# A change to a kernel

A Trainium2 kernel in raw Bass. Each change is traced through the code before it is run; then its result is given, and at the end why.

## The inputs

From the reference program:

~~~python
kernel_name = 'mk_prb_d1_jaxref_r4_178328'
_drawn_inputs = setup_inputs
def setup_inputs(seed: int=0):
    np.random.seed(seed)
    _w = jnp.asarray
    def _L0_attn_setup():
        import jax, jax.numpy as jnp
        import numpy as np
        B, T, C = (64, 64, 256)
        N_HEAD, HEAD_SIZE, KV_RANK = (16, 64, 128)
        BLOCK_SIZE = 64
        key = jax.random.key(seed)
        ks = jax.random.split(key, 5)
        HD = N_HEAD * HEAD_SIZE
        def init(k, shape):
            fan_in = shape[0]
            bound = 1.0 / np.sqrt(fan_in)
            return jax.random.uniform(k, shape, jnp.float32, -bound, bound)
        return {'x': jax.random.normal(ks[0], (B, T, C), jnp.float32), 'w_kv_down': init(ks[1], (C, KV_RANK)), 'w_kv_up': init(ks[2], (KV_RANK, 2 * HD)), 'w_q': init(ks[3], (C, HD)), 'w_out': init(ks[4], (HD, C))}
    _L0_attn_in = _L0_attn_setup()
    def _L0_ffn_setup():
        import jax, jax.numpy as jnp
        import numpy as np
        H = 256
        I = 128
        E = 8
        K = 2
        SI = I * 2
        B, S = (2, 256)
        def _mlp(x, gw, uw, dw):
            return jax.nn.silu(x @ gw.T) * (x @ uw.T) @ dw.T
        key = jax.random.key(seed)
        ks = jax.random.split(key, 9)
        s = 0.02
        return {'x': jax.random.normal(ks[0], (B, S, H), jnp.float32), 'gate_w': jax.random.normal(ks[1], (E, H), jnp.float32) * s, 'lb_bias': jnp.zeros((E,), jnp.float32), 'expert_gate_w': jax.random.normal(ks[2], (E, I, H), jnp.float32) * s, 'expert_up_w': jax.random.normal(ks[3], (E, I, H), jnp.float32) * s, 'expert_down_w': jax.random.normal(ks[4], (E, H, I), jnp.float32) * s, 'shared_gate_w': jax.random.normal(ks[5], (SI, H), jnp.float32) * s, 'shared_up_w': jax.random.normal(ks[6], (SI, H), jnp.float32) * s, 'shared_down_w': jax.random.normal(ks[7], (H, SI), jnp.float32) * s}
    _L0_ffn_in = _L0_ffn_setup()
    _d = {'L0_attn_x': _L0_attn_in['x'], 'L0_attn_w_kv_down': _L0_attn_in['w_kv_down'], 'L0_attn_w_kv_up': _L0_attn_in['w_kv_up'], 'L0_attn_w_q': _L0_attn_in['w_q'], 'L0_attn_w_out': _L0_attn_in['w_out'], 'L0_ffn_gate_w': _L0_ffn_in['gate_w'], 'L0_ffn_lb_bias': _L0_ffn_in['lb_bias'], 'L0_ffn_expert_gate_w': _L0_ffn_in['expert_gate_w'], 'L0_ffn_expert_up_w': _L0_ffn_in['expert_up_w'], 'L0_ffn_expert_down_w': _L0_ffn_in['expert_down_w'], 'L0_ffn_shared_gate_w': _L0_ffn_in['shared_gate_w'], 'L0_ffn_shared_up_w': _L0_ffn_in['shared_up_w'], 'L0_ffn_shared_down_w': _L0_ffn_in['shared_down_w']}
    _x0 = _d['L0_attn_x']
    _d['L0_attn_x'] = jax.random.normal(jax.random.fold_in(jax.random.key(seed), 1), (8, 512, 256), dtype=_x0.dtype)
    del _x0
    return _d
def setup_inputs(seed=0):
    import zlib
    import numpy as np
    out = dict(_drawn_inputs(seed))
    spreads = {'L0_ffn_lb_bias': (0.0, 0.8)}
    factors = {'L0_attn_w_q': 32.606,
     'L0_ffn_gate_w': 7.838,
     'L0_ffn_expert_gate_w': 6.781,
     'L0_ffn_expert_up_w': 6.696,
     'L0_ffn_expert_down_w': 6.707,
     'L0_ffn_shared_gate_w': 3.38,
     'L0_ffn_shared_up_w': 3.345,
     'L0_ffn_shared_down_w': 3.349,
     'L0_attn_w_kv_down': 4.183,
     'L0_attn_w_kv_up': 3.732,
     'L0_attn_w_out': 3.748}
    for name, (base, spread) in spreads.items():
        noise = np.random.default_rng([zlib.crc32(name.encode()), seed]).standard_normal(out[name].shape)
        drawn = base * np.exp(spread * noise) if base else spread * noise
        out[name] = jnp.asarray(drawn.astype(out[name].dtype))
    for name, factor in factors.items():
        out[name] = (out[name] * factor).astype(out[name].dtype)
    return out
~~~

## The kernel

This version passes the check below. Parts that the changes do not touch are left out, as marked.

~~~python
from contextlib import ExitStack
import concourse.bass as bass
from concourse import mybir
F32 = mybir.dt.float32
F32R = mybir.dt.float32r
BF16 = mybir.dt.bfloat16
ALU = mybir.AluOpType
ACT = mybir.ActivationFunctionType
AX = mybir.AxisListType
NBATCH = 8
T = 512
C = 256
NH = 16
NE = 8
NW = NE + 2
EPS = 1e-5
MOE_LAG = 8
PT_AT = [0, 512, 1152, 1024]
PT_Z = 896
PT_W = 1408
P_AT = [0, 128, 384, 768]
class Engines:
    def __init__(self, new_sem):
        self.new_sem = new_sem
        self.lists = {e: [] for e in ("pe", "act", "dve", "pool", "sp")}
        self.sems = {}
# ... lines 27 to 32 stand in the diff
            self.count[name] = 0
        return self.sems[name]
    def wait(self, eng, key):
        name, value = self.done[key]
        if self.seen.get((eng, name), 0) >= value:
            return
        self.seen[eng, name] = value
        sem = self.sems[name]
        self.lists[eng].append(lambda e: e.wait_ge(sem, value))
    def do(self, eng, fn, *needs, mark=None, dma=False):
        for key in needs:
            self.wait(eng, key)
        if mark is None:
            self.lists[eng].append(fn)
            return
        by = 16 if dma else 1
        sem = self.sem(mark[0])
# ... lines 50 to 55 stand in the diff
    ctx = ExitStack()
    with ctx:
        def sb(name, shape, dt=F32):
            return ctx.enter_context(nc.sbuf_tensor(name, shape, dt))
        def pb(name):
            return ctx.enter_context(nc.psum_tensor(name, [128, 512], F32))
        K = Engines(lambda name: ctx.enter_context(nc.semaphore(name)))
        do = K.do
        wqH = sb("wqH", [128, 2, 1024], F32R)
        wqL = sb("wqL", [128, 2, 1024], F32R)
        wkH = sb("wkH", [128, 1024], F32R)
        wkL = sb("wkL", [128, 1024], F32R)
        wvH = sb("wvH", [128, 1024], F32R)
        wvL = sb("wvL", [128, 1024], F32R)
        wdH = sb("wdH", [128, 2, 128], F32R)
        wdL = sb("wdL", [128, 2, 128], F32R)
        woH = sb("woH", [128, 8, 256], F32R)
        woL = sb("woL", [128, 8, 256], F32R)
        wr = sb("wr", [128, 3, 2, 768], F32R)
        xs = sb("xs", [128, 2, 2, 2, 512], F32R)
        lat = sb("lat", [128, 2, 512], F32R)
        vv = sb("vv", [128, 2, 2, 4, 256], F32R)
        qk = sb("qk", [128, 2, 2, 512], F32R)
        stk = sb("stk", [128, 2, 2, 3, 512], F32R)
        pp = sb("pp", [128, 2, 1280])
        ptH = sb("ptH", [128, PT_W], F32R)
        ptL = sb("ptL", [128, PT_W], F32R)
        rb = sb("rb", [128, 512])
        yf = sb("yf", [128, 512])
        yy = sb("yy", [128, 2, 2, 512], F32R)
        acc = sb("acc", [128, 3, 4, 256])
        cb = sb("cb", [128, 2, 512])
        hf = sb("hf", [128, 2, 512])
        hh = sb("hh", [128, 3, 2, 512], F32R)
        ident = sb("ident", [128, 128])
# ... lines 91 to 96 stand in the diff
        mv = sb("mv", [128, 4, 2])
        ve = sb("ve", [128, 4])
        half = sb("half", [128, 4])
        rstd = sb("rstd", [128, 4])
        nmax = sb("nmax", [128, 2, 4])
        rs = sb("rs", [128, 4, 8])
# ... lines 103 to 112 stand in the diff
        block = ctx.enter_context(nc.Block())
        turn = [0]
# ... lines 115 to 125 stand in the diff
            for i, (w, m) in enumerate(terms):
                do("pe", lambda e, o=o, w=w, m=m, i=i: e.matmul(o, w, m, start=(i == 0), stop=(i == len(terms) - 1)),
                   mark=mark if i == len(terms) - 1 else None)
        def three(aH, aL, bH, bL):
            return [(aH, bH), (aH, bL), (aL, bH)]
        def copy(o, i):
            return lambda e: e.activation(o, i, ACT.Copy)
        def sub(o, a, b):
            return lambda e: e.tensor_tensor(o, a, b.bitcast(F32), ALU.subtract)
        do("sp", lambda e: e.dma_start(ident[:, :], consts[:, 0:128]), mark=("id",), dma=True)
# ... lines 136 to 141 stand in the diff
        do("pool", lambda e: e.memset(half[:, :], -0.5), mark=("pcst", "half"))
        do("pool", lambda e: e.memset(ptH[:, PT_Z:PT_Z + 128].bitcast(F32), 0.0), mark=("pcst", "zH"))
        do("pool", lambda e: e.memset(ptL[:, PT_Z:PT_Z + 128].bitcast(F32), 0.0), mark=("pcst", "z"))
        def x_load(b):
            a = acc[:, 1 + b % 2, :, :]
            need = [("xn", b - 2)] if b >= 2 else []
            if b >= 2:
                need.append(("xt", b - 2))
            do("sp", lambda e: e.dma_start(a, x[b].rearrange("(t p) c -> p t c", p=128)), *need,
               mark=(f"xin{b % 2}", b), dma=True)
        x_load(0)
        x_load(1)
        loads = [0]
        def split_weight(oH, oL, src, n):
            i = loads[0]
            loads[0] += 1
            raw = pp[:, i % 2, 0:n]
            do("sp", lambda e: e.dma_start(raw, src), *([("wlo", i - 2)] if i >= 2 else []),
               mark=(f"wraw{i % 2}", i), dma=True)
# ... lines 161 to 167 stand in the diff
                   *([("mv", b - 1, 3)] if b else []), mark=("st", b, t))
            for t in range(4):
                do("dve", lambda e, t=t: e.bn_aggr(mv[:, t, :], st[:, t, :]), ("st", b, t),
                   *([("xn", b - 1), ("ve", b - 1)] if b else []), mark=("mv", b, t))
            do("pool", lambda e: e.tensor_scalar(ve[:, :], mv[:, :, 1], EPS, None, ALU.add),
# ... lines 173 to 225 stand in the diff
        def xs_load(b):
            if b < 2:
                return
            do("sp", lambda e: e.dma_start(xs[:, b % 2, :, :, :].rearrange("p a c n -> p (a c n)").bitcast(F32), xs_d[b]),
               ("xsd", b), ("moe_x", b - 2), ("q", 8 * (b - 1) - 1), mark=(f"xs{b % 2}", b), dma=True)
            K.alias(("xs", b), (f"xs{b % 2}", b))
        def xH(b, c):
            return xs[:, b % 2, 0, c, :]
        def xL(b, c):
            return xs[:, b % 2, 1, c, :]
        def routing():
            step = [0]
            names = {}
            def v(name, n=256):
# ... lines 240 to 300 left out
        K.wait("dve", ("rnk",))
        def split_moe(i):
            raw = cb[:, :, :].rearrange("p a n -> p (a n)")[:, 0:768]
            s = i % 2
            o = hh[:, s, :, :].rearrange("p a n -> p (a n)")
            oH, oL = hh_all[:, 1536 * s:1536 * s + 768], hh_all[:, 1536 * s + 768:1536 * s + 1536]
            do("sp", lambda e: e.dma_start(raw, w_moe[i]), *([("wml", i - 1)] if i else []), mark=("wmr", i), dma=True)
            do("pool", lambda e: e.tensor_copy(oH, raw), ("wmr", i), *([("wmd", i - 2)] if i >= 2 else []),
               mark=("wmh", i))
            do("pool", sub(oL, raw, oH), ("wmh", i), mark=("wml", i))
            do("sp", lambda e: e.dma_start(wm_d[i], hh_all[:, 1536 * s:1536 * s + 1536].bitcast(F32)), ("wml", i),
               mark=(f"wmd{s}", i), dma=True)
            K.alias(("wmd", i), (f"wmd{s}", i))
        hh_all = hh[:, :, :, :].rearrange("p s a n -> p (s a n)")
        def latent(b):
            n, g = bank()
            terms = []
            for c in range(2):
                terms += three(wdH[:, c, :], wdL[:, c, :], xH(b, c), xL(b, c))
# ... lines 320 to 327 stand in the diff
            w = slice(p * 128, p * 128 + 128)
            terms = []
            for c in range(2):
                terms += three(wqH[:, c, w], wqL[:, c, w], xH(b, c), xL(b, c))
# ... lines 332 to 339 stand in the diff
            w = slice(p * 128, p * 128 + 128)
            products(g[:, :], three(wkH[:, w], wkL[:, w], lat[:, 0, :], lat[:, 1, :]), mark=("k", P),
                     needs=[("lat", b), ("w", "k")])
# ... lines 343 to 360 stand in the diff
            w = slice(g4 * 256, g4 * 256 + 256)
            for i in range(2):
                t = slice((2 * half_ + i) * 128, (2 * half_ + i) * 128 + 128)
                products(g[:, i * 256:i * 256 + 256],
                         three(lat[:, 0, t], lat[:, 1, t], wvH[:, w], wvL[:, w]),
                         mark=("vp", Gr, half_, i), needs=[("lat", b), ("w", "v")])
            free = [("PV", 4 * (Gr - 2) + 3)] if Gr >= 2 else []
            oH = vv[:, Gr % 2, 0, 2 * half_:2 * half_ + 2, :]
# ... lines 369 to 376 stand in the diff
            P, h = divmod(n, 2)
            d = stk[:, P % 2, h, :, :]
# ... lines 379 to 393 stand in the diff
                   mark=("S1", n, t))
            if j == 2:
# ... lines 396 to 423 stand in the diff
                    o = bk[:, at + 128 * (t - q0):at + 128 * (t - q0) + 128]
                    do("pe", lambda e, o=o, t=t, kt=kt: e.transpose(
                        o, pp[:, n % 2, P_AT[t] + 128 * kt:P_AT[t] + 128 * kt + 128], ident[:, :]),
                        ("exp", n, t), mark=("T", n, j) if (kt, t) == (tiles[-1][0], 3) else None)
            w = (512, 384, 384)[j]
# ... lines 429 to 443 stand in the diff
                do("pe", lambda e, s=s, t=t: e.transpose(g[:, 128 * t:128 * t + 128], s, ident[:, :]), ("rx", P),
                   mark=("rbp", P) if t == 3 else None)
            do("act", copy(rb[:, :], g[:, :]), ("rbp", P), *([("y", 2 * P - 1)] if P else []), mark=("rb", P))
            freed(n, ("rb", P))
        def attend(n):
            P, h = divmod(n, 2)
# ... lines 450 to 457 stand in the diff
                q0, at, w = (128 * kt, PT_AT[kt], 512 - 128 * kt) if kt < 3 else (256, PT_Z + 0, 256)
                if kt == 2:
                    at = 1152
                if kt == 3:
                    at = 896
# ... lines 463 to 480 stand in the diff
            prev = added.get((b, half_))
            tag = ("add", b, half_, bank_no)
            do("dve", lambda e: e.tensor_tensor(a, a, g[:, :].rearrange("p (t n) -> p t n", t=2), ALU.add),
               need, *([prev] if prev else [("accx", b)]), mark=tag)
# ... lines 485 to 491 stand in the diff
        def out_part(Gr, half_):
            b, g4 = divmod(Gr, 4)
            no, g = bank()
            K.wait("pe", ("yl", 2 * Gr + 1))
            for i in range(2):
                t = slice((2 * half_ + i) * 128, (2 * half_ + i) * 128 + 128)
                terms = []
                for p in range(2):
                    ch = 2 * g4 + p
                    terms += three(yy[:, p, 0, t], yy[:, p, 1, t], woH[:, ch, :], woL[:, ch, :])
                products(g[:, 256 * i:256 * i + 256], terms, mark=("op", Gr, half_, i), needs=[("w", "o")])
            add_part(b, no, g, half_, ("op", Gr, half_, 1))
            if half_:
                K.alias(("outp", Gr), ("op", Gr, 1, 1))
        def ring_load(i):
# ... lines 507 to 511 left out
        cb_last = {}
        def coef_load(b, e_):
# ... lines 514 to 521 left out
            cb_last[b, e_] = i
        def gate_up(b, e_, which):
            i = NW * b + e_
            no, g = bank()
            w = wr[:, i % 3, :, 256 * which:256 * which + 256]
            terms = []
            for c in range(2):
                s = slice(128 * c, 128 * c + 128)
                terms += three(w[:, 0, s], w[:, 1, s], xH(b, c), xL(b, c))
            products(g[:, :], terms, mark=("gu", i, which), needs=[("ring", i), ("xs", b)])
            if e_ == NW - 1 and which:
                K.alias(("moe_x", b), ("gu", i, 1))
            t = hf[:, i % 2, :]
            if which == 0:
# ... lines 536 to 558 stand in the diff
            for t_ in range(2):
                t = slice((2 * half_ + t_) * 128, (2 * half_ + t_) * 128 + 128)
                terms = []
                for i in (i0, i0 + 1):
                    terms += three(hh[:, i % 3, 0, t], hh[:, i % 3, 1, t], wr[:, i % 3, 0, 512:768], wr[:, i % 3, 1, 512:768])
                products(g[:, 256 * t_:256 * t_ + 256], terms, mark=("dn", i0, half_, t_),
                         needs=[("hl", i0), ("hl", i0 + 1)])
            add_part(b, no, g, half_, ("dn", i0, half_, 1))
            if half_:
                K.alias(("down", i0), ("dn", i0, 1, 1))
                K.alias(("down", i0 + 1), ("dn", i0, 1, 1))
        def store(b):
# ... lines 571 to 602 stand in the diff
        for Gr in range(NHT // 4):
# ... lines 604 to 661 stand in the diff
        def _(eng):
            for fn in K.lists["sp"]:
                fn(eng)
        @block.scalar
        def _(eng):
            for fn in K.lists["act"]:
                fn(eng)
        @block.vector
        def _(eng):
            for fn in K.lists["dve"]:
                fn(eng)
        @block.gpsimd
        def _(eng):
            for fn in K.lists["pool"]:
                fn(eng)
        @block.tensor
        def _(eng):
            for fn in K.lists["pe"]:
                fn(eng)
def kernel(**inputs):
# ... lines 682 to 711 left out
    args = [nc.dram_tensor(k, v.shape, mybir.dt.from_np(v.dtype), kind="ExternalInput").ap() for k, v in arrays.items()]
    args.append(nc.dram_tensor("out_0", (NBATCH, T, C), F32, kind="ExternalOutput").ap())
# ... lines 714 to 716 left out
~~~

## The check

Each version is built for the chip and then run in the instruction-level simulator with its race detector on. The run must end, and the outputs must be finite and agree with the reference within bounds. A version can fail by a data race, a semaphore race, a deadlock, NaN or inf, wrong values, a read of memory that it has not written, or a refusal by the build. The simulator fills memory that was never written with NaN and refuses most reads of bytes that still belong to an earlier tile.

## Change 1, to the kernel above

~~~diff
--- before.py
+++ after.py
@@ -27,6 +27,9 @@
         self.count = {}
         self.done = {}
         self.seen = {}
+        self.due = []
+        self.now = 0
+        self.order = 0
     def sem(self, name):
         if name not in self.sems:
             self.sems[name] = self.new_sem("s_" + name)
@@ -50,6 +53,15 @@
         self.count[mark[0]] += by
         self.done[mark] = (mark[0], self.count[mark[0]])
         self.lists[eng].append(lambda e: fn(e).then_inc(sem, by))
+    def later(self, delay, fn):
+        self.order += 1
+        self.due.append((self.now + delay, self.order, fn))
+    def tick(self):
+        self.now += 1
+        ready = sorted((x for x in self.due if x[0] <= self.now), key=lambda x: x[:2])
+        self.due = [x for x in self.due if x[0] > self.now]
+        for _, _, fn in ready:
+            fn()
     def alias(self, key, other):
         self.done[key] = self.done[other]
 def attention_moe_kernel(nc, x, w_q, w_kvd, w_kvu, w_out, gate_w, lb_bias, w_moe, consts, out):
@@ -91,6 +103,8 @@
         identb = sb("identb", [128, 128], BF16)
         maskb = sb("maskb", [128, 256], BF16)
         gw = sb("gw", [128, 2, 8])
+        gwH = sb("gwH", [128, 2, 8], F32R)
+        gwL = sb("gwL", [128, 2, 8], F32R)
         lb = sb("lb", [128, 8])
         ones = sb("ones", [128, 128])
         st = sb("st", [128, 4, 6])
@@ -103,10 +117,7 @@
         rr = sb("rr", [128, 4, 8])
         rx = sb("rx", [128, 512])
         lg = sb("lg", [128, 32, 8])
-        SB = [pb(f"SB{i}") for i in range(3)]
-        PT = [pb(f"PT{i}") for i in range(2)]
-        OB = pb("OB")
-        G = [pb(f"G{i}") for i in range(2)]
+        PS = [pb(f"PS{i}") for i in range(8)]
         xs_d = nc.dram_tensor("xs_scratch", [NBATCH, 128, 2048], F32)
         wm_d = nc.dram_tensor("wm_scratch", [NW, 128, 1536], F32)
         cf_d = nc.dram_tensor("cf_scratch", [2, 128, 128], F32)
@@ -115,11 +126,11 @@
         def bank():
             n = turn[0]
             turn[0] += 1
-            if n >= 2:
-                K.wait("pe", ("gfree", n - 2))
-            return n, G[n % 2]
+            if n >= 8:
+                K.wait("pe", ("free", n - 8))
+            return n, PS[n % 8]
         def freed(n, key):
-            K.alias(("gfree", n), key)
+            K.alias(("free", n), key)
         def products(o, terms, mark=None, needs=()):
             for key in needs:
                 K.wait("pe", key)
@@ -136,6 +147,8 @@
         do("sp", lambda e: e.dma_start(hf[:, 0, 0:256], consts[:, 128:384]), mark=("msk",), dma=True)
         do("sp", lambda e: e.dma_start(gw[:, :, :], gate_w), mark=("gwl",), dma=True)
         do("sp", lambda e: e.dma_start(lb[:, :], lb_bias), mark=("lbl",), dma=True)
+        do("dve", lambda e: e.tensor_copy(gwH[:, :, :], gw[:, :, :]), ("gwl",), mark=("cst", "gwH"))
+        do("dve", sub(gwL[:, :, :], gw[:, :, :], gwH[:, :, :]), ("cst", "gwH"), mark=("cst", "gwL"))
         do("dve", lambda e: e.tensor_copy(identb[:, :], ident[:, :]), ("id",), mark=("cst", "identb"))
         do("dve", lambda e: e.tensor_copy(maskb[:, :], hf[:, 0, 0:256]), ("msk",), mark=("cst", "mask"))
         do("pool", lambda e: e.memset(ones[:, :], 1.0), mark=("pcst", "ones"))
@@ -161,7 +174,7 @@
             do("act", copy(oH, raw), (f"wraw{i % 2}", i), mark=("whi", i))
             do("dve", sub(oL, raw, oH), ("whi", i), (f"wraw{i % 2}", i), mark=("wlo", i))
             return ("wlo", i)
-        def norm(b):
+        def norm_stats(b):
             a = acc[:, 1 + b % 2, :, :]
             for t in range(4):
                 do("dve", lambda e, t=t: e.bn_stats(st[:, t, :], a[:, t, :]), (f"xin{b % 2}", b),
@@ -173,53 +186,64 @@
                ("mv", b, 3), *([("rstd", b - 1)] if b else []), mark=("ve", b))
             do("pool", lambda e: e.tensor_tensor(rstd[:, :], ve[:, :], half[:, :], ALU.pow),
                ("ve", b), ("pcst", "half"), *([("xn", b - 1)] if b else []), mark=("rstd", b))
-            for t in range(4):
-                do("dve", lambda e, t=t: e.tensor_scalar(a[:, t, :], a[:, t, :], mv[:, t, 0:1], rstd[:, t:t + 1],
-                                                         ALU.subtract, ALU.mult),
-                   ("rstd", b), mark=("xn1", b, t))
-            K.alias(("xn", b), ("xn1", b, 3))
+            def scale():
+                for t in range(4):
+                    do("dve", lambda e, t=t: e.tensor_scalar(a[:, t, :], a[:, t, :], mv[:, t, 0:1], rstd[:, t:t + 1],
+                                                             ALU.subtract, ALU.mult),
+                       ("rstd", b), mark=("xn1", b, t))
+                K.alias(("xn", b), ("xn1", b, 3))
+            K.later(4, scale)
+        def xT_parts(b, c):
+            if b < 2:
+                return xs[:, b, 0, c, :], xs[:, b, 1, c, :], []
+            w = wr_flat(b % 2)
+            return (w[:, c * 512:c * 512 + 512], w[:, 1024 + c * 512:1536 + c * 512],
+                    [("xsd", b - 2), ("lgt", b - 2)] if b >= 4 else [])
+        def norm_rows(b, c):
+            a = acc[:, 1 + b % 2, :, :]
             K.wait("pe", ("xn", b))
             K.wait("pe", ("id",))
-            for c in range(2):
-                n, g = bank()
-                for t in range(4):
-                    do("pe", lambda e, g=g, t=t, c=c: e.transpose(g[:, t * 128:t * 128 + 128],
-                                                                a[:, t, c * 128:c * 128 + 128], ident[:, :]),
-                       mark=("xt1", b, c) if t == 3 else None)
-                if b < 2:
-                    oH, oL = xs[:, b, 0, c, :], xs[:, b, 1, c, :]
-                    free = []
-                else:
-                    w = wr[:, b % 2, :, :].rearrange("p a n -> p (a n)")
-                    w = wr_flat(b % 2)
-                    oH, oL = w[:, c * 512:c * 512 + 512], w[:, 1024 + c * 512:1536 + c * 512]
-                    free = [("xsd", b - 2)] if b >= 4 else []
-                do("act", copy(hf[:, c, :], g[:, :]), ("xt1", b, c), ("cst", "mask"),
-                   *([("lgt", b - 1)] if b else []), mark=("xtf", b, c))
-                do("act", copy(oH, g[:, :]), *free, mark=("xth", b, c))
+            n, g = bank()
+            for t in range(4):
+                do("pe", lambda e, t=t: e.transpose(g[:, t * 128:t * 128 + 128], a[:, t, c * 128:c * 128 + 128],
+                                                    ident[:, :]), mark=("xt1", b, c) if t == 3 else None)
+            oH, oL, free = xT_parts(b, c)
+            do("act", copy(oH, g[:, :]), ("xt1", b, c), *free, mark=("xth", b, c))
+            def low():
                 do("dve", sub(oL, g[:, :], oH), ("xth", b, c), mark=("xtl", b, c))
                 freed(n, ("xtl", b, c))
-            K.alias(("xt", b), ("xt1", b, 1))
-            K.alias(("xs", b), ("xtl", b, 1))
-            n, g = bank()
-            K.wait("pe", ("xtf", b, 1))
-            K.wait("pe", ("gwl",))
-            for t in range(4):
-                products(g[:, t * 8:t * 8 + 8], [(hf[:, c, t * 128:t * 128 + 128], gw[:, c, :]) for c in range(2)],
-                         mark=("lgt1", b, t))
-            K.alias(("lgt", b), ("lgt1", b, 3))
-            do("dve", lambda e: e.tensor_tensor(lg[:, 4 * b:4 * b + 4, :],
-                                                g[:, 0:32].rearrange("p (t e) -> p t e", e=8),
-                                                lb[:, :].unsqueeze(1).to_broadcast([128, 4, 8]), ALU.add),
-               ("lgt", b), ("lbl",), mark=("lg", b))
-            freed(n, ("lg", b))
+                if c:
+                    K.alias(("xs", b), ("xtl", b, 1))
+            K.later(1, low)
+            if c:
+                K.alias(("xt", b), ("xt1", b, 1))
+                if b + 2 < NBATCH:
+                    x_load(b + 2)
+        def gate_logits(b):
+            n, g = bank()
+            terms = []
+            for c in range(2):
+                xh, xl, _ = xT_parts(b, c)
+                terms += three(gwH[:, c, :], gwL[:, c, :], xh, xl)
+            products(g[0:8, :], terms, mark=("lgt", b), needs=[("xtl", b, 1), ("cst", "gwL")])
+            do("act", copy(hf[0:8, 1, :], g[0:8, :]), ("lgt", b), *([("lgc", b - 1)] if b else []), mark=("lgr", b))
+            freed(n, ("lgr", b))
             if b >= 2:
                 w = wr_flat(b % 2)
                 do("sp", lambda e: e.dma_start(xs_d[b], w[:, 0:2048].bitcast(F32)), ("xtl", b, 1), ("xth", b, 1),
                    mark=(f"xsd{b % 2}", b), dma=True)
                 K.alias(("xsd", b), (f"xsd{b % 2}", b))
-            if b + 2 < NBATCH:
-                x_load(b + 2)
+        def gate_columns(b):
+            n, g = bank()
+            for t in range(4):
+                do("pe", lambda e, t=t: e.transpose(g[:, 8 * t:8 * t + 8], hf[0:8, 1, 128 * t:128 * t + 128],
+                                                    ident[0:8, 0:8]), ("lgr", b),
+                   mark=("lgc", b) if t == 3 else None)
+            do("dve", lambda e: e.tensor_tensor(lg[:, 4 * b:4 * b + 4, :],
+                                                g[:, 0:32].rearrange("p (t e) -> p t e", e=8),
+                                                lb[:, :].unsqueeze(1).to_broadcast([128, 4, 8]), ALU.add),
+               ("lgc", b), ("lbl",), mark=("lg", b))
+            freed(n, ("lg", b))
         wr_all = wr[:, :, :, :].rearrange("p s a n -> p (s a n)")
         def wr_flat(i):
             return wr_all[:, 2048 * i:2048 * i + 2048]
@@ -320,8 +344,10 @@
             products(g[:, :], terms, mark=("latp", b), needs=[("xs", b), ("w", "d")])
             free = [("k", 8 * b - 1), ("v", 4 * b - 1)] if b else []
             do("act", copy(lat[:, 0, :], g[:, :]), ("latp", b), *free, mark=("lath", b))
-            do("dve", sub(lat[:, 1, :], g[:, :], lat[:, 0, :]), ("lath", b), *free, mark=("lat", b))
-            freed(n, ("lat", b))
+            def low():
+                do("dve", sub(lat[:, 1, :], g[:, :], lat[:, 0, :]), ("lath", b), *free, mark=("lat", b))
+                freed(n, ("lat", b))
+            K.later(1, low)
         def query(P):
             b, p = divmod(P, 8)
             n, g = bank()
@@ -332,8 +358,10 @@
             products(g[:, :], terms, mark=("q", P), needs=[("xs", b), ("w", "q")])
             free = [("stk", P - 1)] if P else []
             do("act", copy(qk[:, 0, 1, :], g[:, :]), ("q", P), *free, mark=("qh", P))
-            do("dve", sub(qk[:, 1, 1, :], g[:, :], qk[:, 0, 1, :]), ("qh", P), *free, mark=("ql", P))
-            freed(n, ("ql", P))
+            def low():
+                do("dve", sub(qk[:, 1, 1, :], g[:, :], qk[:, 0, 1, :]), ("qh", P), *free, mark=("ql", P))
+                freed(n, ("ql", P))
+            K.later(1, low)
         def key(P):
             b, p = divmod(P, 8)
             n, g = bank()
@@ -343,18 +371,22 @@
             free = [("stk", P - 1)] if P else []
             do("act", lambda e: e.activation(qk[:, 0, 0, :], g[:, :], ACT.Copy, scale=0.125), ("k", P), *free,
                mark=("kh", P))
-            do("dve", lambda e: e.scalar_tensor_tensor(qk[:, 1, 0, :], g[:, :], 0.125, qk[:, 0, 0, :].bitcast(F32),
-                                                       ALU.mult, ALU.subtract), ("kh", P), *free, mark=("kl", P))
-            freed(n, ("kl", P))
-            name = f"stk{P % 2}"
-            need = [("qh", P), ("ql", P), ("kh", P), ("kl", P)] + ([("S", 2 * (P - 2) + 1)] if P >= 2 else [])
-            for h in range(2):
-                d = stk[:, P % 2, h, :, :]
-                s = slice(64 * h, 64 * h + 64)
-                for part, (o, i) in enumerate(((d[0:64, 0:2, :], qk[s, 0, :, :]), (d[64:128, 0:2, :], qk[s, 1, :, :]),
-                                               (d[0:64, 2, :], qk[s, 1, 1, :]), (d[64:128, 2, :], qk[s, 0, 1, :]))):
-                    do("sp", lambda e, o=o, i=i: e.dma_start(o.bitcast(F32), i.bitcast(F32)), *need, mark=(name, P, h, part), dma=True)
-            K.alias(("stk", P), (name, P, 1, 3))
+            def low():
+                do("dve", lambda e: e.scalar_tensor_tensor(qk[:, 1, 0, :], g[:, :], 0.125, qk[:, 0, 0, :].bitcast(F32),
+                                                           ALU.mult, ALU.subtract), ("kh", P), *free, mark=("kl", P))
+                freed(n, ("kl", P))
+            def stack():
+                name = f"stk{P % 2}"
+                need = [("qh", P), ("ql", P), ("kh", P), ("kl", P)] + ([("S", 2 * (P - 2) + 1)] if P >= 2 else [])
+                for h in range(2):
+                    d = stk[:, P % 2, h, :, :]
+                    s = slice(64 * h, 64 * h + 64)
+                    for part, (o, i) in enumerate(((d[0:64, 0:2, :], qk[s, 0, :, :]), (d[64:128, 0:2, :], qk[s, 1, :, :]),
+                                                   (d[0:64, 2, :], qk[s, 1, 1, :]), (d[64:128, 2, :], qk[s, 0, 1, :]))):
+                        do("sp", lambda e, o=o, i=i: e.dma_start(o.bitcast(F32), i.bitcast(F32)), *need, mark=(name, P, h, part), dma=True)
+                K.alias(("stk", P), (name, P, 1, 3))
+            K.later(1, low)
+            K.later(2, stack)
         def value(Gr, half_):
             b, g4 = divmod(Gr, 4)
             n, g = bank()
@@ -369,8 +401,10 @@
             oL = vv[:, Gr % 2, 1, 2 * half_:2 * half_ + 2, :]
             gg = g[:, :].rearrange("p (t n) -> p t n", t=2)
             do("act", copy(oH, gg), ("vp", Gr, half_, 1), *free, mark=("vh", Gr, half_))
-            do("dve", sub(oL, gg, oH), ("vh", Gr, half_), *free, mark=("vl", Gr, half_))
-            freed(n, ("vl", Gr, half_))
+            def low():
+                do("dve", sub(oL, gg, oH), ("vh", Gr, half_), *free, mark=("vl", Gr, half_))
+                freed(n, ("vl", Gr, half_))
+            K.later(1, low)
             if half_:
                 K.alias(("v", Gr), ("vp", Gr, 1, 1))
         def scores(n, j):
@@ -379,15 +413,14 @@
             kk, q1, q2 = d[:, 0, :], d[:, 1, :], d[:, 2, :]
             K.wait("pe", ("stk", P))
             K.wait("pe", ("cst", "mask"))
-            if n:
-                K.wait("pe", ("exp", n - 1, j + 1))
+            no, g = bank()
             tiles = (0, 1) if j == 0 else (j + 1,)
             for t in tiles:
                 w = max(256, 128 * (t + 1))
                 at = 256 if t == 1 else 0
-                o = SB[j][:, at:at + w]
+                o = g[:, at:at + w]
                 q = slice(128 * t, 128 * t + 128)
-                m = (SB[j][:, at:at + 256], maskb[:, :]) if t == 0 else (SB[j][:, at + 128 * t:at + 128 * t + 128], maskb[:, 0:128])
+                m = (g[:, at:at + 256], maskb[:, :]) if t == 0 else (g[:, at + 128 * t:at + 128 * t + 128], maskb[:, 0:128])
                 do("pe", lambda e, o=o, q=q, w=w: e.matmul(o, q1[:, q], kk[:, 0:w], start=True, stop=False))
                 do("pe", lambda e, o=o, q=q, w=w: e.matmul(o, q2[:, q], kk[:, 0:w], start=False, stop=False))
                 do("pe", lambda e, m=m: e.matmul(m[0], identb[:, :], m[1], start=False, stop=True),
@@ -396,28 +429,26 @@
                 K.alias(("S", n), ("S1", n, 3))
             free = [("exp", n - 2, tiles[-1])] if n >= 2 else []
             if j == 0:
-                do("dve", lambda e: e.tensor_reduce(nmax[:, n % 2, 0:2], SB[0][:, :].rearrange("p (t k) -> p t k", t=2),
+                do("dve", lambda e: e.tensor_reduce(nmax[:, n % 2, 0:2], g[:, :].rearrange("p (t k) -> p t k", t=2),
                                                     AX.X, ALU.max, negate=True), ("S1", n, 1), *free, mark=("max", n, j))
             else:
                 w = 128 * (j + 2)
-                do("dve", lambda e: e.tensor_reduce(nmax[:, n % 2, j + 1:j + 2], SB[j][:, 0:w], AX.X, ALU.max,
+                do("dve", lambda e: e.tensor_reduce(nmax[:, n % 2, j + 1:j + 2], g[:, 0:w], AX.X, ALU.max,
                                                     negate=True), ("S1", n, j + 1), *free, mark=("max", n, j))
-            for t in tiles:
-                w = 128 * (t + 1)
-                at = 256 if t == 1 else 0
-                free = [("T", n - 2, min(t, 2))] if n >= 2 else [("wlo", loads[0] - 1), ("wlo", loads[0] - 2)]
-                if n >= 8:
-                    free.append(("rr", P - 4))
-                do("act", lambda e, t=t, w=w, at=at: e.activation(
-                    pp[:, n % 2, P_AT[t]:P_AT[t] + w], SB[j][:, at:at + w], ACT.Exp, bias=nmax[:, n % 2, t:t + 1],
-                    accum_out=rs[:, P % 4, 2 * t + h:2 * t + h + 1]), ("max", n, j), *free, mark=("exp", n, t))
-        pt_turn = [0]
+            def exps():
+                for t in tiles:
+                    w = 128 * (t + 1)
+                    at = 256 if t == 1 else 0
+                    free = [("T", n - 2, min(t, 2))] if n >= 2 else [("wlo", loads[0] - 1), ("wlo", loads[0] - 2)]
+                    if n >= 8:
+                        free.append(("rr", P - 4))
+                    do("act", lambda e, t=t, w=w, at=at: e.activation(
+                        pp[:, n % 2, P_AT[t]:P_AT[t] + w], g[:, at:at + w], ACT.Exp, bias=nmax[:, n % 2, t:t + 1],
+                        accum_out=rs[:, P % 4, 2 * t + h:2 * t + h + 1]), ("max", n, j), *free, mark=("exp", n, t))
+                freed(no, ("exp", n, tiles[-1]))
+            K.later(1, exps)
         def transposes(n, j):
-            i = pt_turn[0]
-            pt_turn[0] += 1
-            bk = PT[i % 2]
-            if i >= 2:
-                K.wait("pe", ("ptf", i - 2))
+            no, bk = bank()
             tiles = [(j, j, 0)] if j < 2 else [(3, 3, 0), (2, 2, 128)]
             for kt, q0, at in tiles:
                 for t in range(q0, 4):
@@ -429,15 +460,19 @@
             at = (0, 512, 1024)[j]
             free = [("PV", n - 1)] if n else [("pcst", "z")]
             do("act", copy(ptH[:, at:at + w], bk[:, 0:w]), ("T", n, j), *free, mark=("pth", n, j))
-            do("dve", sub(ptL[:, at:at + w], bk[:, 0:w], ptH[:, at:at + w]), ("pth", n, j), *free, mark=("ptl", n, j))
-            K.alias(("ptf", i), ("ptl", n, j))
+            def low():
+                do("dve", sub(ptL[:, at:at + w], bk[:, 0:w], ptH[:, at:at + w]), ("pth", n, j), *free,
+                   mark=("ptl", n, j))
+                freed(no, ("ptl", n, j))
+            K.later(1, low)
         def recip(P):
             free = [("rx", P - 4)] if P >= 4 else []
             do("dve", lambda e: e.reciprocal(rr[:, P % 4, :], rs[:, P % 4, :]),
                *[("exp", 2 * P + h, t) for h in range(2) for t in range(4)], *free, mark=("rr", P))
-            do("pool", lambda e: e.tensor_copy(rx[:, :].rearrange("p (a n) -> p a n", a=8),
+            do("dve", lambda e: e.tensor_copy(rx[:, :].rearrange("p (a n) -> p a n", a=8),
                                                rr[:, P % 4, :].unsqueeze(2).to_broadcast([128, 8, 64])), ("rr", P),
                *([("rbp", P - 1)] if P else []), mark=("rx", P))
+        def recip_rows(P):
             n, g = bank()
             for t in range(4):
                 s = rx[:, 128 * t:128 * t + 128]
@@ -450,8 +485,9 @@
             Gr = n // 4
             c = slice(64 * (n % 4), 64 * (n % 4) + 64)
             vt = lambda a, kt: vv[:, Gr % 2, a, kt, c]
-            for key_ in (("vl", Gr, 1), ("ptl", n, 0)) + ((("y", n - 1),) if n else ()):
-                K.wait("pe", key_)
+            K.wait("pe", ("vl", Gr, 1))
+            K.wait("pe", ("ptl", n, 0))
+            no, ob = bank()
             first = True
             for kt in range(4):
                 K.wait("pe", ("ptl", n, min(kt, 2)))
@@ -463,18 +499,21 @@
                 for a, m in ((0, ptH), (0, ptL), (1, ptH)):
                     last = kt == 3 and a == 1
                     do("pe", lambda e, kt=kt, a=a, m=m, q0=q0, at=at, w=w, f=first, l=last: e.matmul(
-                        OB[0:64, q0:q0 + w], vt(a, kt), m[:, at:at + w], start=f, stop=l),
+                        ob[0:64, q0:q0 + w], vt(a, kt), m[:, at:at + w], start=f, stop=l),
                         mark=("PV", n) if last else None)
                     first = False
             free = [("yl", P - 1), ("yh", P - 1)] if P else []
             s = slice(64 * h, 64 * h + 64)
-            do("dve", lambda e: e.tensor_tensor(yf[s, :], OB[0:64, :], rb[s, :], ALU.mult), ("PV", n), ("rb", P),
+            do("dve", lambda e: e.tensor_tensor(yf[s, :], ob[0:64, :], rb[s, :], ALU.mult), ("PV", n), ("rb", P),
                *free, mark=("y", n))
+            freed(no, ("y", n))
             if h:
                 i = P % 2
-                free = [("outp", P // 2 - 1)] if P >= 2 else []
-                do("act", copy(yy[:, i, 0, :], yf[:, :]), ("y", n), ("y", n - 1), *free, mark=("yh", P))
-                do("pool", sub(yy[:, i, 1, :], yf[:, :], yy[:, i, 0, :]), ("yh", P), *free, mark=("yl", P))
+                free2 = [("outp", P // 2 - 1)] if P >= 2 else []
+                K.later(1, lambda: do("act", copy(yy[:, i, 0, :], yf[:, :]), ("y", n), ("y", n - 1), *free2,
+                                      mark=("yh", P)))
+                K.later(2, lambda: do("pool", sub(yy[:, i, 1, :], yf[:, :], yy[:, i, 0, :]), ("yh", P), *free2,
+                                      mark=("yl", P)))
         added = {}
         def add_part(b, bank_no, g, half_, need, last=False):
             a = acc[:, b % 2, 2 * half_:2 * half_ + 2, :]
@@ -485,7 +524,7 @@
             added[b, half_] = tag
             freed(bank_no, tag)
         def acc_load(b):
-            free = [("store", b - 2)] if b >= 2 else [("norm_x",)] * (b % 2)
+            free = [("store", b - 2)] if b >= 2 else [("norm_x",) if b else ("wol", 1)]
             do("sp", lambda e: e.dma_start(acc[:, b % 2, :, :], x[b].rearrange("(t p) c -> p t c", p=128)),
                *free, mark=(f"accx{b % 2}", b), dma=True)
             K.alias(("accx", b), (f"accx{b % 2}", b))
@@ -536,23 +575,25 @@
                 free = [("hl", i - 2), ("hhi", i - 2)] if i >= 2 else [("cfd",)]
                 do("act", lambda e: e.activation(t, g[:, :], ACT.Tanh, scale=0.5), ("gu", i, 0), *free,
                    mark=("tanh", i))
-                do("dve", lambda e: e.scalar_tensor_tensor(t, t, 1.0, g[:, :], ALU.add, ALU.mult), ("tanh", i),
-                   mark=("sg", i))
-                freed(no, ("sg", i))
+                def gated():
+                    do("dve", lambda e: e.scalar_tensor_tensor(t, t, 1.0, g[:, :], ALU.add, ALU.mult), ("tanh", i),
+                       mark=("sg", i))
+                    freed(no, ("sg", i))
+                K.later(1, gated)
+                if e_ < NE:
+                    j = cb_last[b, e_]
+                    K.later(2, lambda: do("pool", lambda e: e.tensor_tensor(t, t, cb[:, j % 2, :], ALU.mult),
+                                          ("sg", i), (f"cb{j % 2}", j), mark=("hc", j)))
                 return
-            do("dve", lambda e: e.scalar_tensor_tensor(t, t, 0.5, g[:, :], ALU.mult, ALU.mult), ("gu", i, 1),
-               ("sg", i), mark=("h", i))
-            freed(no, ("h", i))
-            if e_ < NE:
-                j = cb_last[b, e_]
-                do("pool", lambda e: e.tensor_tensor(t, t, cb[:, j % 2, :], ALU.mult), ("h", i), (f"cb{j % 2}", j),
-                   mark=("hc", j))
-                ready = ("hc", j)
-            else:
-                ready = ("h", i)
             free = [("down", i - 3)] if i >= 3 else [("wmd", NW - 1), ("wmd", NW - 2)]
-            do("act", copy(hh[:, i % 3, 0, :], t), ready, *free, mark=("hhi", i))
-            do("pool", sub(hh[:, i % 3, 1, :], t, hh[:, i % 3, 0, :]), ("hhi", i), *free, mark=("hl", i))
+            def times_up():
+                do("dve", lambda e: e.scalar_tensor_tensor(t, t, 0.5, g[:, :], ALU.mult, ALU.mult), ("gu", i, 1),
+                   ("hc", cb_last[b, e_]) if e_ < NE else ("sg", i), mark=("h", i))
+                freed(no, ("h", i))
+            K.later(1, times_up)
+            K.later(2, lambda: do("act", copy(hh[:, i % 3, 0, :], t), ("h", i), *free, mark=("hhi", i)))
+            K.later(3, lambda: do("pool", sub(hh[:, i % 3, 1, :], t, hh[:, i % 3, 0, :]), ("hhi", i), *free,
+                                  mark=("hl", i)))
         def down(b, e2, half_):
             i0 = NW * b + e2
             no, g = bank()
@@ -571,32 +612,41 @@
             do("sp", lambda e: e.dma_start(out[b].rearrange("(t p) c -> p t c", p=128), acc[:, b % 2, :, :]),
                added[b, 0], added[b, 1], mark=(f"st{b % 2}", b), dma=True)
             K.alias(("store", b), (f"st{b % 2}", b))
-        for c in range(1):
+        def w_down():
             K.alias(("w", "d"), split_weight(wdH[:, :, :].rearrange("p c n -> p (c n)"),
                                              wdL[:, :, :].rearrange("p c n -> p (c n)"), w_kvd, 256))
-        norm(0)
-        for c in range(2):
-            k_ = split_weight(wqH[:, c, :], wqL[:, c, :], w_q[:, c * 1024:c * 1024 + 1024], 1024)
-        K.alias(("w", "q"), k_)
-        K.alias(("w", "k"), split_weight(wkH[:, :], wkL[:, :], w_kvu[:, 0:1024], 1024))
-        K.alias(("w", "v"), split_weight(wvH[:, :], wvL[:, :], w_kvu[:, 1024:2048], 1024))
-        wof = [a[:, :, :].rearrange("p c n -> p (c n)") for a in (woH, woL)]
-        for c in range(2):
+        def w_query():
+            for c in range(2):
+                k_ = split_weight(wqH[:, c, :], wqL[:, c, :], w_q[:, c * 1024:c * 1024 + 1024], 1024)
+            K.alias(("w", "q"), k_)
+        def w_key():
+            K.alias(("w", "k"), split_weight(wkH[:, :], wkL[:, :], w_kvu[:, 0:1024], 1024))
+        def w_value():
+            K.alias(("w", "v"), split_weight(wvH[:, :], wvL[:, :], w_kvu[:, 1024:2048], 1024))
+        def w_output(c):
             s = slice(c * 1024, c * 1024 + 1024)
-            k_ = split_weight(wof[0][:, s], wof[1][:, s], w_out[:, s], 1024)
-        K.alias(("w", "o"), k_)
+            raw = acc[:, 0, :, :].rearrange("p t n -> p (t n)")
+            oH, oL = (a[:, :, :].rearrange("p c n -> p (c n)")[:, s] for a in (woH, woL))
+            do("sp", lambda e: e.dma_start(raw, w_out[:, s]), *([("wol", 0)] if c else []), mark=("wor", c), dma=True)
+            def split():
+                do("act", copy(oH, raw), ("wor", c), mark=("woh", c))
+                do("dve", sub(oL, raw, oH), ("woh", c), mark=("wol", c))
+                K.alias(("w", "o"), ("wol", c))
+            K.later(6, split)
         NHT = NBATCH * NH
         jobs = {}
         def at(s, fn, *args):
             jobs.setdefault(s, []).append((fn, args))
         for b in range(NBATCH):
             s = 16 * b
-            at(s - 8, xs_load, b)
+            at(s - 6, xs_load, b)
             at(s - 4, latent, b)
-            at(s + 3, acc_load, b)
+            at(min(s + 4, MOE_LAG - 1 + 15 * b), acc_load, b)
         for Gr in range(NHT // 4):
             at(4 * Gr + 5, out_part, Gr, 0)
             at(4 * Gr + 6, out_part, Gr, 1)
+        at(-3, w_key)
+        at(-2, w_value)
         for P in range(NHT // 2):
             at(2 * P - 4, query, P)
             at(2 * P - 3, key, P)
@@ -604,58 +654,78 @@
             at(4 * Gr - 2, value, Gr, 0)
             at(4 * Gr - 1, value, Gr, 1)
         for b in range(1, NBATCH):
-            at(b - 2, norm, b)
+            at(b - 2, norm_stats, b)
+            at(b - 1, norm_rows, b, 0)
+            at(b - 1, norm_rows, b, 1)
+            at(b - 1, gate_logits, b)
+            at(b, gate_columns, b)
+        at(-4, gate_logits, 0)
+        at(-3, gate_columns, 0)
+        for c in range(2):
+            at(c, w_output, c)
         for i in range(NW):
             at(i // 2 - 1, split_moe, i)
         def norms_done():
             K.alias(("norm_x",), ("xt", NBATCH - 1))
-            K.alias(("ln_free",), ("lgt", NBATCH - 1))
-        at(6, norms_done)
-        at(6, routing)
+            K.alias(("ln_free",), ("lgc", NBATCH - 1))
+        at(7, norms_done)
+        at(7, routing)
+        seq = []
+        total = NW * NBATCH
+        for i in range(total + 2):
+            b, e_ = divmod(i, NW)
+            if i < total:
+                seq.append(([(coef_load, (b, e_))] if e_ < NE else []) + [(gate_up, (b, e_, 0))])
+                seq.append([(gate_up, (b, e_, 1))])
+            if i % 2 == 0 and i:
+                b, e2 = divmod(i - 2, NW)
+                seq.append([(down, (b, e2, 0))])
+                seq.append([(down, (b, e2, 1))] + [(ring_load, (j,)) for j in (i + 1, i + 2) if j < total])
+        for k, group in enumerate(seq):
+            for fn, args in group:
+                at(MOE_LAG + k * (NHT - MOE_LAG) // len(seq) + (k >= len(seq) - 2), fn, *args)
         for b in range(NBATCH):
-            seq = []
-            for e2 in range(0, NW, 2):
-                for e_ in (e2, e2 + 1):
-                    pre = []
-                    if e_ < NE:
-                        pre.append((coef_load, (b, e_)))
-                    seq.append(pre + [(gate_up, (b, e_, 0))])
-                    seq.append([(gate_up, (b, e_, 1))])
-                seq.append([(down, (b, e2, 0))])
-                seq.append([(down, (b, e2, 1))] + [("ring", NW * b + e2 + 3), ("ring", NW * b + e2 + 4)])
-            for k, group in enumerate(seq):
-                s = 16 * b + MOE_LAG + k * 16 // len(seq)
-                for fn, args in group:
-                    if fn == "ring":
-                        if args < NW * NBATCH:
-                            at(s, ring_load, args)
-                    else:
-                        at(s, fn, *args)
-            at(16 * b + MOE_LAG + 15, store, b)
+            at(min(16 * b + 25, NHT + 2), store, b)
         for i in range(3):
             at(7, ring_load, i)
+        pe_jobs = (norm_rows, gate_logits, gate_columns, latent, query, key, value, out_part, gate_up, down)
         last = max(jobs)
+        norm_stats(0)
+        w_down()
+        for _ in range(4):
+            K.tick()
+        for c in range(2):
+            norm_rows(0, c)
+            K.tick()
+        w_query()
         for s in range(min(jobs), last + 1):
             steps = []
             if -1 <= s < NHT - 1:
                 steps += [(scores, (s + 1, j)) for j in range(3)]
             if s % 2 and 0 < s < NHT:
-                steps.insert(min(1, len(steps)), (recip, (s // 2,)))
+                steps.insert(min(1, len(steps)), (recip_rows, (s // 2,)))
             if 1 <= s <= NHT:
                 steps.append((attend, (s - 1,)))
             if 0 <= s < NHT:
                 steps += [(transposes, (s, j)) for j in range(3)]
+            if s % 2 == 0 and 0 <= s < NHT:
+                steps.append((recip, (s // 2,)))
             fill = jobs.get(s, [])
-            total = max(1, len(steps))
+            parts = max(1, len(steps))
             done = 0
             for i, (fn, args) in enumerate(steps):
                 fn(*args)
-                upto = len(fill) * (i + 1) // total
+                K.tick()
+                upto = len(fill) * (i + 1) // parts
                 for f, a in fill[done:upto]:
                     f(*a)
+                    if f in pe_jobs:
+                        K.tick()
                 done = upto
             for f, a in fill[done:]:
                 f(*a)
+                for _ in range(4):
+                    K.tick()
         for b in (NBATCH - 2, NBATCH - 1):
             K.wait("sp", ("store", b))
         @block.sync
~~~

### Trace

1. Hunks, in order.
- Engines gains `later`/`tick`, a deferral queue.
- New `gwH`, `gwL` (F32R, 64 bytes per partition each). `SB/PT/OB/G` become `PS[0..7]`; `bank()` turns over 8 and waits `("free", n-8)`.
- `norm` splits into `norm_stats`, `norm_rows`, `gate_logits`, `gate_columns`. Logits come from F32R parts of x in `xs`/`wr`, through `hf[0:8,1,:]` and four transposes.
- `latent/query/key/value/transposes` defer the low part. `scores` takes a bank and defers exps.
- `rx` copy moves from Pool to DVE; `recip_rows` is separated.
- `attend` takes a bank; `yh`/`yl` are deferred.
- `acc_load(0)` waits `("wol",1)`.
- `gate_up` applies the coefficient before the up product.
- `w_output` stages in `acc[:,0]`; the job schedule is rebuilt.

2. Deadlock in general. `wait` looks up `self.done[key]`, so a key must already be emitted, and every printed wait points at an earlier emission. Emission order is therefore an order in which all queues can advance. The danger moves to the build: a deferred mark not yet emitted would raise a KeyError. The next steps count ticks.

3. Norm deferral, `K.later(4, scale)`. `norm_stats(1)` sits at step -1 in `[key1, value(0,1), norm_stats1, split_moe0, split_moe1]`, after the second of three scores. Ticks: third score 1; step 0 first score 2, query(2) 3, second score 4, which fires `scale`. The next fill entry is `norm_rows(1,0)`, which waits `("xn",1)`: just in time. `norm_stats(2)` is entry 4 of 8 over 7 parts: two ticks remain, then score 3 and key(2) 4, then gate_columns(1), then rows. `norm_stats(4)`: 1 tick, score 2, key 3, score 4, then rows. Steps 4 to 6 leave more. For batch 0, four ticks are explicit. Closed.

4. Are banks released in time? Each bank user but `routing`, which calls `freed` itself at once, is a step or in `pe_jobs`, so one tick follows it, and `freed` happens at once or after one tick; `n-8` is always aliased. The last reader is the alias: DVE low after ACT high (`xth` then `xtl`), the last `exp` for scores, `y` for PV, `sg`/`h` for gate/up. Each later PE write waits for it, so two engines do not meet in a bank. For `j == 0`, `tensor_reduce` waits `("S1", n, 1)`, after both halves. Each score tile ends its group before the next `start=True`, so clearing bits on the bank harms nothing. Closed.

5. Gate logits. `g[0:8,:]` has lhsT `gwH[:, c, :]` [128,8] and a 512-column moving operand: one bank. `gwH` and `gwL` are written on DVE after `("gwl",)`, and PE waits `("cst","gwL")`. The ACT copy fills `hf[0:8,1,:]`; transposes of [8,128] with `ident[0:8,0:8]` give [128,8]. Rewrite waits `("lgc", b-1)`, emitted one job earlier. The dropped high-low term is the lo×lo one; that error is tiny against logits of order one, so a top-k flip is unlikely though not impossible.

6. `wr` as source of logits. `xT_parts` for b>=4 waits `("xsd", b-2)` and `("lgt", b-2)`, so slot reuse covers the new PE reads. At step 7 `ring_load` overwrites `wr`; its lines are left out. It is emitted after `routing`, and `ln_free` now aliases `("lgc",7)`, which follows `lgr` and `lgt`. Whether `ring_load` waits for that, or only for `xsd`, is not printed. A routing DMA on SP ahead of it would also order it. This is the one open spot.

7. `hf` and the mask. The removed `xtf` copy waited `("cst","mask")` before overwriting `hf[:,0]`. The next overwriter is `routing`, which begins on ACT, after exps that wait `max`, which waits `S1`, whose PE queue waited `("cst","mask")`. Closed. `hf[:,1]` is next written by `routing`, which needs all `lg` and hence all `lgc`, and then by tanh 1; for i<2 the tanh waits `("cfd",)`, the routing's result.

8. Weight staging. Five `split_weight` calls remain (indices 0 to 4), all emitted by step -2. The first exps run at step -1 and wait wlo 4 and 3, covering both `pp` halves. `w_output(1)` waits `("wol",0)`, six ticks after step 0's call: step 1 places it after part 7, well past. `acc_load(0)` is at step 4, after `wol` 1. `("wol",c)` follows `("woh",c)`, so both readers of `acc[:,0]` are done. `out_part(0,0)` is at step 5. `wor` DMAs are serialised by `wol`, so that semaphore has no overlap.

9. Could `yh` need `("outp", P//2-1)` too early? For P=2Gr+2 it fires at the tick after `attend` (fourth part) in step 4Gr+6, where `out_part(Gr,1)` is also filled. It must be among the first `len*3//8` entries. Step 6: 7 entries, placed after the second part. Step 26: xs_load is first and out_part second of 8, limit 3. Step 42: at least 6 entries, limit 2. Step 82: acc_load, out_part, query, value, two groups, limit 2. Step 126: out_part and two gate_ups, 3*3//8 = 1, entry 0. Closed, narrowly.

10. MoE chain. 240 groups give step 8 + k//2; the last two get 128. `hc` is due at T+2; `times_up`, queued at T+1, is also due at T+2 with later order, so `("hc", j)` exists. `hl` needs 3 ticks: before `gate_up(i,0)` reads `("hl", i-2)` there are gu(i-2,1), gu(i-1,0), gu(i-1,1). For i=3, `("down",0)` is aliased at k=7, before k=9. The product 0.5·(1+tanh)·g·coef·u is unchanged in value. Shared experts use `sg`.

11. Batch boundaries. moe_x(b) is at 15b+21 and xs_load(b+2) at 16b+26. For b=7, xs_load is at 106, latent at 108, first gate_up at 112. The last down of b is at 15b+23, the last out_part at 16b+18, store at 16b+25; acc_load(7) at 112 follows store(5) at 105. At 130 `out_part(31,1)` precedes `store(7)`. `down(7,8,0)` at 128 follows gate_up at 126.

12. `recip(P)` closes step 2P, after exps of 2P+1; `recip_rows(P)` is second part of step 2P+1, before `attend(2P)` waits `("rb",P)`. The DVE `rx` copy waits `rr` explicitly and `("rbp",P-1)`; broadcast SBUF input is legal there.

13. Space. Large buffers through `hh` total 201 KiB = 205824 bytes; the visible small ones with `gwH`/`gwL` add 5552, giving 211376 against about 212992. The growth is 128 bytes and appears to fit; PSUM stays at 8 banks.

14. Weighing. No printed line gives a failure. The riskiest new access is the logits matmul reading `wr`, closed for reuse by `("lgt", b-2)` and for the ring by order after `routing` as far as shown. The tightest build-time order is step 9, which holds. The forecast is a pass.

Verdict before the run: it passes the check (chance of passing: 82 in 100).

### Result

The version passed the check.

## Why change 1 passed

A near version failed with a data race:

~~~text
RaceCondition: Single-core race (core 0)
WRITE(acc) without proper synchronization with prior op READ(acc) that updates s_st1 to 64, but this WRITE only waited on s_st1 >= 48. The prior op is SDMA packets on HWDGE queue of SP (qSPDynamicHW) engines 0,1,2,3,4,5,6,7,8,9,10,11,12,13,14,15 (#724 on engine 0).
Prior Instruction I-1282 :  SP DMACopy wait:S[s_add]>=143 out=[dt.float32@out_0_set+917504:[[256, 128], [32768, 4], [1, 256]]] in=[dt.float32@acc_set+1024:[[3072, 128], [256, 4], [1, 256]]] queue=qSPDynamicHW mode=Copy oob_is_err=True cce_op=AluOpType.bypass single_packet=False ant_dge_precooked=True  update:S[s_st1]+=16
[cut]
~~~

From that version to this one:

~~~diff
--- before.py
+++ after.py
@@ -643,5 +643,4 @@
             at(s - 4, latent, b)
             at(min(s + 4, MOE_LAG - 1 + 15 * b), acc_load, b)
-            at(s + 25 if b < NBATCH - 1 else s + 18, store, b)
         for Gr in range(NHT // 4):
             at(4 * Gr + 5, out_part, Gr, 0)
@@ -686,4 +685,6 @@
             for fn, args in group:
                 at(MOE_LAG + k * (NHT - MOE_LAG) // len(seq) + (k >= len(seq) - 2), fn, *args)
+        for b in range(NBATCH):
+            at(min(16 * b + 25, NHT + 2), store, b)
         for i in range(3):
             at(7, ring_load, i)
~~~

The schedule's tightest ending is batch 7. `out_part(31,1)` falls at step 4·31+6 = 130, and so does `store(7)`, since min(137, 130) = 130. The code's rule is that jobs of one step run in the order in which `at` registered them, and `store` waits only on `added[b, 0], added[b, 1]` as they stand when it is emitted. Here the store loop comes after the `out_part` loop, so the last add is emitted first; the downs end at step 128.

The near version registered `store` before the `out_part` loop, also at step 130 (112+18). The message fits. `out_0_set+917504` is 7·512·256, batch 7, and `acc_set+1024` is slot 1. Each batch makes 8+10 = 18 adds, 144 in all, yet the store waited `s_add>=143`, one short. `s_st1` counts batches 1, 3, 5, 7, so 64 is this store and 48 is `store(5)`, which `acc_load(7)` had waited for. The writing instruction is cut off; likely it is the DVE add of `out_part(31,1)`, which waits for its own product and the previous add, never for the store.

Elsewhere bank reuse holds by `K.wait("pe", ("free", n - 8))`, aliased to the bank's last reader.

On a chip. No chip run of this version is shown, and a pass in the simulator leaves that open.

The trace in hindsight. The forecast was right. Step 11 decided it: "At 130 `out_part(31,1)` precedes `store(7)`" is the order that the near version lacked, though it did not count the adds.

Step 3 is false in one place: for `norm_stats(4)`, "score 4" is `recip_rows`, the second part of odd step 3; the fourth tick still comes before `norm_rows(4,0)`. Step 5's "emitted one job earlier" is also false: for b from 2 to 7, `gate_columns(b-1)` comes three jobs before `gate_logits(b)`, with both `norm_rows` calls between, so the key still exists. Step 10's "unchanged in value" holds only up to rounding, since the coefficient is now multiplied in before the up product. Step 12's "second part" fails for P=63: step 127 has no scores, so `recip_rows(63)` is its first part, still before `attend(126)`.

Step 6 left `ring_load` open, its lines being left out; the run met no race there in the simulator. Step 5's claim that a top-k flip is unlikely was a guess; the outputs stayed within bounds. The build bears out step 13's conclusion that the buffers fit; it shows no total.

To carry over. When a schedule registers jobs per step and a store takes its waits from a table at emission, check that the last update of that buffer is registered before the store wherever both land on one step, and count the semaphore to its final value.
